# A change to a kernel

A Trainium2 kernel in raw Bass. Each change is traced through the code before it is run; then its result is given, and at the end why.

## The inputs

The reference program's inputs, by name, type and shape:

~~~text
L0_attn_inputs: float32 [1, 2048, 1024]
L0_attn_conv_w: float32 [3, 1024, 768]
L0_attn_conv_b: float32 [768]
L0_attn_wq: float32 [256, 16, 64]
L0_attn_bq: float32 [16, 64]
L0_attn_wk: float32 [256, 16, 64]
L0_attn_bk: float32 [16, 64]
L0_attn_wv: float32 [256, 16, 64]
L0_attn_bv: float32 [16, 64]
L0_attn_wo: float32 [16, 64, 256]
L0_attn_bo: float32 [256]
L0_attn_proj_w: float32 [256, 1024]
L0_attn_proj_b: float32 [1024]
L0_ffn_weight: float32 [1024, 1024]
L0_ffn_bias: float32 [1024]
L0_ffn_gate_w: float32 [8, 1024]
L0_ffn_in_channel_scale: float32 [8, 1024]
L0_ffn_out_channel_scale: float32 [8, 1024]
~~~

## The kernel

This version passes the check below. Parts that the changes do not touch are left out, as marked.

~~~python
from collections import namedtuple
from contextlib import ExitStack
import concourse.bass as bass
from concourse import mybir
F32 = mybir.dt.float32
F32R = mybir.dt.float32r
ALU = mybir.AluOpType
ACT = mybir.ActivationFunctionType
AX = mybir.AxisListType
P = 128
T = 2048
D = 1024
KD = D // P
E = 8
QROWS = 32
W = 256
WC = W // P
NCH = 3 * WC
TAPS = 3
H = 16
DH = 64
HE = H * DH
KH = HE // P
EPS = 1e-5
MASKED = -8e9
SCALE = 0.125
HALF = 512
FTOK = 256
FT = FTOK // P
NG = T // FTOK
PIECES = [[], [0], [1], [2, 3]]
def wait(eng, sem, value):
    if not isinstance(value, int) or value > 0:
        eng.wait_ge(sem, value)
def group_loop(eng, body):
    for g in range(NG):
        body(g, g % 2)
def first_round(g):
    return isinstance(g, int) and g == 0
def early(g):
    return isinstance(g, int) and g < 2
def late(g):
    return isinstance(g, int) and g == NG - 1
def exists(g):
    return not isinstance(g, int) or 0 <= g < NG
def halves(cols):
    middle = (cols.start + cols.stop) // 2
    return slice(cols.start, middle), slice(middle, cols.stop)
SET_UP = ("first_loaded", "gate_loaded", "bias_loaded", "scales_loaded", "rows_zeroed", "adder_scales", "bias_halved", "w_signed",
          "w_loaded0", "w_loaded1", "w_loaded2", "w_loaded3")
# ... lines 51 to 58 left out
def feed_forward(nc, sems, set_up, turn, src, dst, w_t, bias, gate_t, ics, ocs, ident, X, conv, sb, banks):
    tag = f"f{turn + 1}"
    def sem(name):
        return sems.enter_context(nc.semaphore(f"{tag}_{name}"))
# ... lines 63 to 123 left out
    def by_two(g):
        return isinstance(g, int) and g >= NG - 2
    def normed_bank(g, c):
        return p_t if by_two(g) and c % 2 else p_n
    def normed_planes(g, c):
        return normed_bank(g, c)[:].rearrange("p (k s m) -> p k s m", k=4, s=4)
    def plane_part(g, c, planes):
        return Xp[:, c % 2 * 4:c % 2 * 4 + 4, planes, bass.ds(g * (FTOK // 4) + (c // 2 * 32 + 1), 32)]
    def scale_bank(g, k):
        if first_round(g):
            return (p_s[:, 0, :], p_s[:, 1, :], p_n[:], p_t[:])[k % 4]
        return p_s[:, k % 2, :]
    def sync(sp):
        def load_x(g, p):
            if isinstance(g, int) and g in (2, 3):
                sp.wait_ge(t_full, 4 * g - 4)
            sp.dma_start(xin[:, p], srcv[g]).then_inc(x_loaded[p], 16)
        def load_tiles():
            sp.dma_start(xin[:, 0, 0, :], srcv[0][:, 0, :]).then_inc(first_loaded, 16)
            sp.dma_start(xin[:, 0, 1, :], srcv[0][:, 1, :]).then_inc(x_loaded[0], 16)
        def load_gate():
            sp.wait_ge(rows_zeroed, 1 + 2 * turn)
            sp.dma_start(gateT[:, 0:KD * E].rearrange("p (k e) -> p k e", e=E),
                         gate_t.rearrange("(k p) e -> p k e", p=P)).then_inc(gate_loaded, 16)
        def load_scales():
            sp.wait_ge(rows_zeroed, 2 + 2 * turn)
            for q in range(4):
                for rows, scales in zip(scale_rows, (ics, ocs)):
                    sp.dma_start(rows[32 * q:32 * q + E, :], scales).then_inc(scales_loaded, 16)
        def load_w(s):
            sp.dma_start(w_raw[:, 2 * s:2 * s + 2, :], wv[s]).then_inc(w_loaded[s], 16)
        def load_bias():
            sp.dma_start(hbias[:], bias.partition_broadcast(P)).then_inc(bias_loaded, 16)
        def load_res(g, t):
            if first_round(g):
                sp.wait_ge(adder_scales, 9 + 9 * turn)
            sp.dma_start(res[:, t, :], srcv[g][:, t, :]).then_inc(res_loaded[t], 16)
        def store(g, p):
            sp.wait_ge(y_done, 4 * g + 4)
            sp.dma_start(dstv[g], y[:, p]).then_inc(y_stored[p], 16)
# ... lines 164 to 178 left out
        def stored():
            for count in y_stored:
                sp.wait_ge(count, 16 * (NG // 2) + 1)
        return SyncSteps(load_x, load_tiles, load_gate, load_scales, load_w, load_bias, load_res, store, stored, body)
    def pool(pool):
        def zero_gate():
            pool.memset(gateT[:], 0.0).then_inc(rows_zeroed, 1)
        def zero_scales():
            pool.memset(scale_rows[0], 0.0)
            pool.memset(scale_rows[1], 0.0).then_inc(rows_zeroed, 1)
        def set_half():
            pool.memset(minus_half[:], -0.5).then_inc(consts, 1)
        def zero_routing():
            pool.memset(rt4[:], 0.0).then_inc(consts, 1)
            if X is not None:
                pool.memset(Xp[:, :, :, 0:1], 0.0).then_inc(consts, 1)
                pool.memset(Xp[:, :, :, ROW - 1:ROW], 0.0).then_inc(consts, 1)
        def halve_bias():
            pool.wait_ge(bias_loaded, 16 + 16 * turn)
            for half in halves(slice(0, D)):
                for part in halves(half):
                    last = pool.tensor_scalar(hbias[:, part], hbias[:, part], 0.5, None, ALU.mult)
            last.then_inc(bias_halved, 1)
        def power(g):
            if first_round(g):
                pool.wait_ge(consts, 1)
            wait(pool, x_normed, g)
            pool.wait_ge(ln_var, g + 1)
            pool.tensor_tensor(rstd[:], vpe[:], minus_half[:], ALU.pow).then_inc(ln_rstd, 1)
        def differences(g):
            quads = bass.ds(g * (FTOK // 4) + 1, FTOK // 4)
            pool.wait_ge(n_copied, 4 * g + 5)
            for to, of in ((2, 0), (3, 1)):
                for k in (slice(0, KD // 2), slice(KD // 2, KD)):
                    last = pool.tensor_tensor(Xp[:, k, to, quads], Xp[:, k, to, quads], Xp[:, k, of, quads], ALU.subtract)
            last.then_inc(differenced, 1)
        def body(g, p):
# ... lines 216 to 219 left out
            for q in range(4):
                t, h = q // 2, slice(q % 2 * HALF, q % 2 * HALF + HALF)
                pool.wait_ge(res_loaded[t], 16 * g + 16)
                for part in halves(h):
# ... lines 224 to 244 left out
    def vector(dve):
        def start():
            started = y_stored + ([n_full, n_copied, n_rstd, y_normed] if X is not None else [])
            for n, count in enumerate(started):
                dve.memset(start_cells[:, n:n + 1], 0.0).then_inc(count, 1)
        def constants():
            dve.tensor_reduce(four_to_one[:], ident[:].rearrange("p (q r) -> p r q", q=4)[:, 0:E, :], AX.X, ALU.add).then_inc(adder_scales, 1)
            for q in range(4):
                dve.memset(minus_low[32 * q:32 * q + 32, :], -1.0 if q % 2 else 0.0).then_inc(adder_scales, 1)
# ... lines 254 to 266 left out
        def mean_var(g):
            dve.wait_ge(ln_stats, g + 1)
            dve.memset(wait_cell[:], 0.0)
            for t in range(FT):
                last = dve.bn_aggr(mv[:, t, :], st6[:, t])
            last.then_inc(ln_mean, 1)
            dve.wait_ge(ln_mean, g + 1)
            wait(dve, ln_rstd, g)
            dve.tensor_scalar(vpe[:], mv[:, :, 1], EPS, None, ALU.add).then_inc(ln_var, 1)
        def stats(g, p):
            for t in range(FT):
                tile_stats(g, p, t)
            mean_var(g)
        def normalise_tile(g, p, t):
            dve.wait_ge(ln_rstd, g + 1)
            done = dve.tensor_scalar(xin[:, p, t, :], xin[:, p, t, :], mv[:, t, 0:1], rstd[:, t:t + 1], ALU.subtract, ALU.mult)
            if t == FT - 1:
                done.then_inc(x_normed, 1)
        def normalise(g, p):
            for t in range(FT):
                normalise_tile(g, p, t)
        def scale_parts(n):
            rows, high, out = scale_rows[n], rounded[n], (ics3, ocs3)[n]
            dve.wait_ge(consts, 2)
            dve.wait_ge(adder_scales, 5 + 2 * n + 9 * turn)
            dve.wait_ge(scales_loaded, 128 + 128 * turn)
            dve.tensor_copy(high[:], rows).then_inc(adder_scales, 1)
            dve.wait_ge(adder_scales, 6 + 2 * n + 9 * turn)
            dve.scalar_tensor_tensor(out[:], high[:].bitcast(F32), minus_low[:, 0:1], rows, ALU.mult,
                                     ALU.add).then_inc(adder_scales, 1)
        def softmax_begin(g):
            log = p_r[:, 0:FT * E].rearrange("p (t e) -> p t e", t=FT)
            dve.wait_ge(lt_full, g + 1)
            wait(dve, r_full, g)
            dve.tensor_reduce(r_max[:], log, AX.X, ALU.max).then_inc(sm_step, 1)
            dve.wait_ge(sm_step, 6 * g + 1)
            dve.tensor_tensor(r_exp[:], log, r_max[:].unsqueeze(2).broadcast_to([P, FT, E]),
                              ALU.subtract).then_inc(sm_step, 1)
        def softmax_end(g):
# ... lines 306 to 309 left out
            dve.wait_ge(sm_step, 6 * g + 4)
            dve.tensor_tensor(r_exp[:], r_exp[:], r_max[:].unsqueeze(2).broadcast_to([P, FT, E]),
                              ALU.mult).then_inc(sm_step, 1)
            dve.wait_ge(sm_step, 6 * g + 5)
            dve.tensor_copy(r_hi[:], r_exp[:]).then_inc(sm_step, 1)
# ... lines 315 to 320 left out
        def softmax(g):
            softmax_begin(g)
            softmax_end(g)
        def scale(g, p, k):
            bank = scale_bank(g, k)
            dve.wait_ge(s_full, 8 * g + k + 1)
            dve.tensor_tensor(bank[:, FTOK:HALF], xT[p][:, k, :], bank[:, 0:FTOK], ALU.mult).then_inc(scaled, 1)
        def low(g, p, k):
            dve.wait_ge(hi_done, 8 * g + k + 1)
            wait(dve, m_full, 4 * g - 4)
            dve.tensor_tensor(a_lo[p][:, k, :], scale_bank(g, k)[:, FTOK:HALF], a_hi[p][:, k, :].bitcast(F32),
                              ALU.subtract).then_inc(lo_done, 1)
        def out_stats(g, p, t):
            dve.wait_ge(y_done, 4 * g + 2 * t + 2)
            if t == 0:
                wait(dve, y_normed, g + 1)
            for h in range(2):
                last = dve.bn_stats(nst6[:, t, h, :], y[:, p, t, h * HALF:h * HALF + HALF])
            if t == FT - 1:
                last.then_inc(n_stats, 1)
        def out_mean_var(g):
            dve.wait_ge(n_stats, g + 1)
            dve.memset(wait_cell[:], 0.0)
            for t in range(FT):
                last = dve.bn_aggr(nmv[:, t, :], nst6[:, t])
            last.then_inc(n_mean, 1)
            dve.wait_ge(n_mean, g + 1)
            wait(dve, n_rstd, g + 1)
            dve.tensor_scalar(nvpe[:], nmv[:, :, 1], EPS, None, ALU.add).then_inc(n_var, 1)
        def out_normalise(g, p, t):
            dve.wait_ge(n_rstd, g + 2)
            dve.wait_ge(y_stored[p], 8 * (g - p) + 17)
            done = dve.tensor_scalar(y[:, p, t, :], y[:, p, t, :], nmv[:, t, 0:1], nrstd[:, t:t + 1],
                                     ALU.subtract, ALU.mult)
            if t == FT - 1:
                done.then_inc(y_normed, 1)
        def last_stats(t):
            g, p = NG - 1, (NG - 1) % 2
# ... lines 359 to 369 left out
        def last_normalise(t):
            dve.wait_ge(n_rstd, NG + t + 1)
            dve.tensor_scalar(res[:, t, :], y[:, (NG - 1) % 2, t, :], nmv[:, t, 0:1], nrstd[:, t:t + 1],
                              ALU.subtract, ALU.mult).then_inc(y_normed, 1)
        def difference(g, c):
            dve.wait_ge(n_copied, 4 * g + c + 2)
            dve.tensor_tensor(plane_part(g, c, slice(2, 4)), normed_planes(g, c)[:, :, 2:4, :], plane_part(g, c, slice(0, 2)),
                              ALU.subtract).then_inc(n_differenced, 1)
        def body(g, p):
            for q in range(4):
# ... lines 380 to 432 left out
                dve.tensor_tensor(y[:, p, q // 2, q % 2 * HALF:q % 2 * HALF + HALF], p_m[:, q % 2, :],
                                  oscale[:, q % 2, :], ALU.mult).then_inc(m_scaled, 1)
        return VectorSteps(start, constants, tile_stats, mean_var, stats, normalise_tile, normalise, scale_parts,
                           softmax_begin, softmax_end, softmax, scale, low, None if X is None else last_stats, None if X is None else last_normalise,
                           None if X is None else difference, body)
    def scalar(act):
        def copy_t(g, p, q):
            act.wait_ge(t_full, 4 * g + q + 1)
            wait(act, scaled, 8 * g - 16 + 2 * q + 2)
            bank = p_n if early(g) and q % 2 else p_t
            act.copy(xT[p][:, 2 * q:2 * q + 2, :], bank[:].rearrange("p (k t) -> p k t", k=2)).then_inc(t_copied, 1)
        def copy_logits(g):
            act.wait_ge(l_full, g + 1)
            act.copy(logT[:], p_r[:, 0:FTOK]).then_inc(l_copied, 1)
        def exponent(g):
            act.wait_ge(sm_step, 6 * g + 2)
            act.activation(r_exp[:], r_exp[:], ACT.Exp).then_inc(sm_exp, 1)
        def copy_routing(g, p):
            act.wait_ge(r_full, g + 1)
            act.copy(rT[:, p, :], p_r[:, 0:FTOK]).then_inc(r_copied, 1)
        def high(g, p, k):
            act.wait_ge(scaled, 8 * g + k + 1)
            wait(act, m_full, 4 * g - 4)
            act.copy(a_hi[p][:, k, :], scale_bank(g, k)[:, FTOK:HALF]).then_inc(hi_done, 1)
        def sign_w(k):
            act.wait_ge(w_loaded[k // 2], 16 + 16 * turn)
            act.activation(wsign[:, k, :], w_raw[:, k, :], ACT.Sign).then_inc(w_signed, 1)
        def copy_normed(g, c):
            act.wait_ge(n_full, 4 * g + c + 2)
            planes = slice(0, 2) if by_two(g) else slice(0, 4)
            act.copy(plane_part(g, c, planes), normed_planes(g, c)[:, :, planes, :]).then_inc(n_copied, 1)
        def body(g, p):
# ... lines 465 to 493 left out
    def tensor(pe):
# ... lines 495 to 507 left out
        def logits(g, p):
            if first_round(g):
                pe.wait_ge(gate_loaded, 16 + 16 * turn)
            pe.wait_ge(t_copied, 4 * g + 4)
            wait(pe, r_copied, g)
            for k in range(KD):
                rows = slice(QROWS * (k % 4), QROWS * (k % 4) + QROWS)
                last = pe.matmul(p_r[rows, 0:FTOK], gateT[:, k * E:k * E + QROWS], xT[p][:, k, :], start=(k < 4), stop=(k >= KD - 4))
            last.then_inc(l_full, 1)
        def logits_back(g):
            if first_round(g):
                pe.wait_ge(adder_scales, 1 + 9 * turn)
            pe.wait_ge(l_copied, g + 1)
            for t in range(FT):
                last = pe.matmul(p_r[:, t * E:t * E + E], logT[:, t * P:t * P + P], four_to_one[:], start=True, stop=True)
            last.then_inc(lt_full, 1)
        def routing(g):
            pe.wait_ge(routing_ready, g + 1)
            for t in range(FT):
                last = pe.transpose(p_r[:, t * P:t * P + P], rt4[:, t, :], ident[:])
            last.then_inc(r_full, 1)
        def in_scale(g, p, k):
            pe.wait_ge(r_copied, g + 1)
            if first_round(g) and k == 0:
                pe.wait_ge(adder_scales, 7 + 9 * turn)
            if not first_round(g):
                wait(pe, lo_done, 8 * g + k - 1)
            elif k >= 2:
                wait(pe, lo_done, k - 3)
                pe.wait_ge(t_copied, 8)
            pe.matmul(scale_bank(g, k)[:, 0:FTOK], ics3[:, k * P:k * P + P], rT[:, p, :],
                      start=True, stop=True).then_inc(s_full, 1)
        def out_scale(g, p, q):
            wait(pe, o_copied, 4 * g + q)
            if first_round(g) and q == 0:
                pe.wait_ge(adder_scales, 9 + 9 * turn)
            pe.matmul(p_o[:], rT[:, p, q // 2 * P:q // 2 * P + P], ocs3[:, q % 2 * HALF:q % 2 * HALF + HALF],
                      start=True, stop=True).then_inc(o_full, 1)
# ... lines 546 to 612 left out
def first_phase(nc, block, sems, set_up, x, x1, w_t, bias, gate_t, ics, ocs, ident, X, conv, conv_banks):
    with ExitStack() as ctx:
        def sb(name, shape, dt=F32):
            if name == "w_raw":
                return nc.alloc_sbuf_tensor_at("f1_w_raw", shape, dt, offset=conv.at)
            return ctx.enter_context(nc.sbuf_tensor(f"f1_{name}", shape, dt))
        def ps(name, shape):
            return ctx.enter_context(nc.psum_tensor(f"f1_{name}", shape, F32))
# ... lines 621 to 646 left out
        def _(pool):
            f = first.pool(pool)
            f.zero_gate()
            f.zero_scales()
            f.set_half()
            f.zero_routing()
            f.power(0)
            f.power(1)
            f.power(2)
            f.halve_bias()
            group_loop(pool, f.body)
# ... lines 658 to 747 left out
ROW = QUADS4 + 2
KQ = KD // 2
STAGES = 3
RING = 3
PAIRS = STAGES * NCH * 2
ENTRIES = 2 * PAIRS
UNITS_C = STAGES * NCH
EARLY = (NG - 2) * (FTOK // 4)
def by_tile(planes):
    return planes.rearrange("p s (t m) -> p t s m", t=GT)
class Convolution:
    def __init__(self, nc, sems, at, conv_w):
        def sem(name):
            return sems.enter_context(nc.semaphore(f"c_{name}"))
        def sb(name, shape, dt=F32, offset=None):
            size = 4
            for n in shape[1:]:
                size *= n
            if offset is None:
                offset = self.end
                self.end += -(-size // 32) * 32
            return nc.alloc_sbuf_tensor_at(f"c_{name}", shape, dt, offset=offset)
# ... lines 770 to 791 left out
    def first_split_high(self, act, c):
        act.wait_ge(self.chunk_used, 16 * (UNITS_C - 1) + c // KQ * 8 + c % KQ + 1)
        act.wait_ge(self.first_taken, 2 * NCH + c + 1)
        act.wait_ge(self.y_final, c + 1)
        tokens = by_tile(self.Y[:, c, :, 0:GTOK // 4])
        act.copy(self.xs[0][:, c, :].rearrange("p (t s m) -> p t s m", t=GT, s=4), tokens).then_inc(self.xs_hi, 1)
    def first_split_low(self, dve, c):
        high, low = (x[:, c, :].rearrange("p (t s m) -> p t s m", t=GT, s=4) for x in self.xs)
        tokens = by_tile(self.Y[:, c, :, 0:GTOK // 4])
        dve.wait_ge(self.xs_hi, c + 1)
        dve.tensor_tensor(low, tokens, high.bitcast(F32), ALU.subtract).then_inc(self.xs_lo, 1)
    def used(self, i):
        return 8 * (i // 2 + 1) if i < 4 else 4 * (i + 1)
    def half(self, i):
        slot, part = ((0, 0), (1, 0), (0, 1), (1, 1), (2, 0), (2, 1))[i % (2 * RING)]
        return self.ring_f[:, slot, part, :]
    def slot_free(self, i):
        last = 2 * PAIRS // STAGES
        return self.used(last - (4, 3, 1)[i - last] if i < last + RING else i - RING)
    def first_data(self, dve, Xp, ks, cols):
        quads = slice(cols.start + 1, cols.stop + 1)
        for f in range(2):
            dve.scalar_tensor_tensor(self.vf[:, f, ks, cols], Xp[:, ks, 2, quads], -2.0 if f else 2.0, Xp[:, ks, 3, quads],
                                     ALU.mult, ALU.add).then_inc(self.data_ready, ks.stop - ks.start)
    def early_data(self, dve, Xp, pair):
        self.first_data(dve, Xp, slice(2 * pair, 2 * pair + 2), slice(0, EARLY))
    def late_data(self, dve, Xp, half):
        self.first_data(dve, Xp, slice(KQ * half, KQ * half + KQ), slice(EARLY, QUADS4))
    def early_product(self, pe, out, k, f):
        i, q = k // KQ * 2 + f, k % KQ
        pe.wait_ge(self.filter_ready, i + 1)
        pe.wait_ge(self.data_ready, k // 2 * 4 + 2 * f + 2)
        pe.matmul(out, self.half(i)[:, q * P:q * P + P], self.vf[:, f, k, 0:EARLY], start=k == 0, stop=k == KD - 1)
    def load(self, sp, n):
        j, c, h = n // (2 * NCH), n // 2 % NCH, n % 2
        if 2 <= n < 2 * NCH + 2 or n >= 4 * NCH + 2:
            sp.wait_ge(self.filter_ready, 2 * (n - 2) + 2)
        elif n >= 2 * NCH + 2:
            sp.wait_ge(self.sum_made, 2 * (n - 2 - 2 * NCH) + 2)
        taps = slice(0, TAPS, 1 if j < 2 else 2)
        sp.dma_start(self.raw[:, h, taps, :], self.conv_w[c, h, :, taps, :]).then_inc(self.raw_loaded[h], 16)
    def outer_scale(self, act, n):
        h = n % 2
        act.wait_ge(self.raw_loaded[h], 16 * (n // 2) + 16)
        act.mul(self.raw[:, h, 2, :], self.raw[:, h, 2, :], 4.0).then_inc(self.outer_scaled, 1)
    def outer_sum(self, pool, n):
        h = n % 2
        if n < 2 * NCH:
            pool.wait_ge(self.outer_scaled, n + 1)
        else:
            pool.wait_ge(self.raw_loaded[h], 16 * (n // 2) + 16)
        for part in halves(slice(0, KQ * P)):
            last = pool.tensor_tensor(self.raw[:, h, 0, part], self.raw[:, h, 0, part], self.raw[:, h, 2, part], ALU.add)
        last.then_inc(self.outer_made, 1)
    def first_filter(self, dve, n, f):
        i, h = 2 * n + f, n % 2
        dve.wait_ge(self.outer_made, n + 1)
        if i >= 2 * RING:
            dve.wait_ge(self.chunk_used, self.used(i - 2 * RING))
        dve.scalar_tensor_tensor(self.half(i), self.raw[:, h, 1, :], -2.0 if f else 2.0, self.raw[:, h, 0, :],
                                 ALU.mult, ALU.add).then_inc(self.filter_ready, 1)
def conv_phase(nc, block, sems, conv, conv_b, Yd, X, attention_weights, x_room, biases, p_m, first):
    def sem(name):
        return sems.enter_context(nc.semaphore(f"c_{name}"))
# ... lines 856 to 866 left out
    with ExitStack() as ctx:
        p_u = ctx.enter_context(nc.psum_tensor("c_p_u", [P, 4, QUADS4], F32))
# ... lines 869 to 871 left out
        def plane(k, s, first=1):
            return Xp[:, k, s, first:first + QUADS4]
        def refill(r):
            return 4 * (r // 8) + r % 4, r // 4 % 2
# ... lines 876 to 898 left out
        def _(pool):
            def shift(k):
                wait(pool, plane_step, 7 * k - 5)
                for part in halves(slice(0, QUADS4)):
                    last = pool.tensor_tensor(room[:, 0, part], plane(k, 3, 0)[:, part], plane(k, 1, 0)[:, part], ALU.add)
                last.then_inc(shifted, 1)
                wait(pool, plane_step, 7 * k - 3)
                for part in halves(slice(0, QUADS4)):
                    last = pool.tensor_tensor(room[:, 1, part], plane(k, 0, 2)[:, part], plane(k, 0)[:, part], ALU.subtract)
                last.then_inc(shifted, 1)
# ... lines 909 to 918 left out
            def high(n, f):
                i, h = 2 * n + f, n % 2
                if n < 4 * NCH:
                    act.wait_ge(sum_made, i - 4 * NCH + 1)
                    source = p_u[:, 2 * h + f, :]
                else:
                    act.wait_ge(raw_loaded[h], 16 * (n // 2) + 16)
                    source = raw[:, h, 2 * f, :]
                act.wait_ge(chunk_used, conv.slot_free(i))
                act.copy(ring[:, i % RING, 0, :], source).then_inc(filter_high, 1)
            def second_high(k):
                act.wait_ge(plane_step, 7 * k + 7)
                act.copy(vh[:, 0, k, :], plane(k, 0)).then_inc(data_hi, 1)
                act.copy(vh[:, 1, k, :], plane(k, 3)).then_inc(data_hi, 1)
            def third_high(r):
                k, f = refill(r)
                act.wait_ge(chunk_used, 16 * (2 * NCH - 1) + r + 1)
                act.copy(vh[:, f, k, :], plane(k, 1 + f)).then_inc(data_hi, 1)
            def take_second(n):
                act.wait_ge(chunk_used, 16 * n + 16)
                wait(act, first_taken, n)
                act.mul(room[:, 2], p_m[:, n % 2, 1, :], 1.0 / 24).then_inc(second_taken, 1)
# ... lines 941 to 1001 left out
        def _(dve):
            def planes(k):
                done = 7 * k
                p0, p1, r, w = (plane(k, s) for s in range(4))
                dve.wait_ge(data_ready, 16 + 8 * (k // KQ) + 8)
                dve.wait_ge(shifted, 2 * k + 2)
                wait(dve, plane_step, done)
                dve.scalar_tensor_tensor(p_u[:, 0, :], p1, -3.0, w, ALU.mult, ALU.add).then_inc(plane_step, 1)
                dve.scalar_tensor_tensor(p_u[:, 1, :], room[:, 0], 4.0, w, ALU.mult, ALU.add).then_inc(plane_step, 1)
                dve.scalar_tensor_tensor(p0, p0, -3.0, r, ALU.mult, ALU.add).then_inc(plane_step, 1)
                dve.scalar_tensor_tensor(r, r, -5.0, room[:, 1], ALU.mult, ALU.add).then_inc(plane_step, 1)
                dve.wait_ge(plane_step, done + 2)
                dve.scalar_tensor_tensor(p1, p1, -4.0, p_u[:, 1, :], ALU.mult, ALU.add).then_inc(plane_step, 1)
                dve.wait_ge(plane_step, done + 3)
                dve.tensor_tensor(w, p_u[:, 0, :], p0, ALU.subtract).then_inc(plane_step, 1)
                dve.tensor_tensor(p0, p_u[:, 0, :], p0, ALU.add).then_inc(plane_step, 1)
            def sums(n):
                h = n % 2
                dve.wait_ge(outer_made, n + 1)
                if n < 2 * NCH + 2:
                    dve.wait_ge(plane_step, 7 * KD)
                else:
                    dve.wait_ge(filter_ready, 2 * n - 2)
                dve.tensor_tensor(p_u[:, 2 * h, :], raw[:, h, 0, :], raw[:, h, 1, :], ALU.add).then_inc(sum_made, 1)
                dve.tensor_tensor(p_u[:, 2 * h + 1, :], raw[:, h, 0, :], raw[:, h, 1, :], ALU.subtract).then_inc(sum_made, 1)
            def finish(n, f):
                i, h = 2 * n + f, n % 2
                if n < 2 * NCH:
                    conv.first_filter(dve, n, f)
                else:
                    dve.wait_ge(filter_high, i - 4 * NCH + 1)
                    source = p_u[:, 2 * h + f, :] if n < 4 * NCH else raw[:, h, 2 * f, :]
                    dve.tensor_tensor(ring[:, i % RING, 1, :], source, ring[:, i % RING, 0, :].bitcast(F32),
                                      ALU.subtract).then_inc(filter_ready, 1)
            def second_low(r):
                k, f = refill(r)
                dve.wait_ge(data_hi, 2 * k + f + 1)
                dve.wait_ge(chunk_used, 16 * (NCH - 1) + r + 1)
                dve.tensor_tensor(vl[:, f, k, :], plane(k, 3 * f), vh[:, f, k, :].bitcast(F32), ALU.subtract).then_inc(data_ready, 1)
            def third_low(r):
                k, f = refill(r)
                dve.wait_ge(data_hi, 16 + r + 1)
                dve.tensor_tensor(vl[:, f, k, :], plane(k, 1 + f), vh[:, f, k, :].bitcast(F32), ALU.subtract).then_inc(data_ready, 1)
            def add(n):
                j, c = n // NCH, n % NCH
                first, second = p_m[:, n % 2, 0, :], p_m[:, n % 2, 1, :]
                if j == 0:
                    dve.wait_ge(second_taken, n + 1)
                    dve.scalar_tensor_tensor(Y[:, c, 0], first, 1.0 / 24, room[:, 2], ALU.mult, ALU.add)
                    dve.scalar_tensor_tensor(Y[:, c, 3], first, 1.0 / 24, room[:, 2], ALU.mult, ALU.subtract).then_inc(first_taken, 1)
                if j == 1:
                    dve.wait_ge(second_taken, n + 1)
                    dve.scalar_tensor_tensor(second, first, -1.0 / 6, room[:, 1], ALU.mult, ALU.subtract).then_inc(y_added, 1)
                    dve.scalar_tensor_tensor(first, first, -1.0 / 6, room[:, 0], ALU.mult, ALU.add).then_inc(y_added, 1)
                    dve.wait_ge(y_scaled, c + 1)
                    dve.wait_ge(y_added, 5 * c + 1)
# ... lines 1058 to 1062 left out
                if j == 2:
                    dve.wait_ge(chunk_used, 16 * n + 16)
                    dve.wait_ge(y_added, 5 * c + 5)
                    dve.scalar_tensor_tensor(Y[:, c, 0], first, 0.25, Y[:, c, 0], ALU.mult, ALU.add).then_inc(first_taken, 1)
                    dve.tensor_tensor(Y[:, c, 3], second, Y[:, c, 3], ALU.add).then_inc(y_final, 1)
            for n in range(2, 2 * NCH):
# ... lines 1069 to 1072 left out
                if n - 2 < KD:
                    planes(n - 2)
            sums(2 * NCH)
            for r in range(8):
                second_low(r)
            finish(2 * NCH, 0)
            sums(2 * NCH + 1)
            for r in range(8, 12):
                second_low(r)
# ... lines 1082 to 1087 left out
            finish(2 * NCH + 1, 1)
            sums(2 * NCH + 2)
            for n in range(2 * NCH + 2, 4 * NCH):
                if n + 1 < 4 * NCH:
                    sums(n + 1)
                finish(n, 0)
                if n % 2:
# ... lines 1095 to 1119 left out
        def _(pe):
            def bank_taken(n, f):
                if n < 2:
                    return
                if f == 0:
                    pe.wait_ge(first_taken, n - 1)
                elif n - 2 < NCH:
                    pe.wait_ge(second_taken, n - 1)
                elif n - 2 < 2 * NCH:
                    pe.wait_ge(first_taken, n - 1)
                else:
                    pe.wait_ge(y_final, n - 2 - 2 * NCH + 1)
            def product(n, h, f, q):
                j, c = n // NCH, n % NCH
                i, k = 4 * n + 2 * h + f, KQ * h + q
                slot, cols = i % RING, slice(q * P, q * P + P)
                start, stop = h == 0 and q == 0, h == 1 and q == KQ - 1
                if q == 0:
                    pe.wait_ge(filter_ready, i + 1)
                if c == 0:
                    pe.wait_ge(data_ready, 16 * (j + 1) + 8 * h + 4 * f + (q + 1 if j else KQ))
                out = p_m[:, n % 2, f, :]
                if j == 0:
                    quads = slice(0 if c else EARLY, QUADS4)
                    last = pe.matmul(out[:, quads], conv.half(i)[:, cols], vf[:, f, k, quads], start=start, stop=stop)
                else:
                    pe.matmul(out, ring[:, slot, 0, cols], vh[:, f, k, :], start=start, stop=False)
                    pe.matmul(out, ring[:, slot, 0, cols], vl[:, f, k, :], start=False, stop=False)
                    last = pe.matmul(out, ring[:, slot, 1, cols], vh[:, f, k, :], start=False, stop=stop)
                last.then_inc(chunk_used, 1)
            for n in range(UNITS_C):
                for h in range(2):
                    if n == 0:
                        for q in range(KQ):
                            for f in range(2):
                                product(n, h, f, q)
                    else:
                        for f in range(2):
                            if h == 0:
                                bank_taken(n, f)
                            for q in range(KQ):
                                product(n, h, f, q)
GT = 4
GTOK = GT * P
AG = T // GTOK
QUADS = H // 4
UNITS = QUADS * GT
SLOTS = 4
T_LAG, V_LAG = 3, 4
ROUNDS = UNITS + V_LAG
WEIGHTS = ("wq", "wk", "wv", "wo")
def general(first, last):
    rounds = [[] for _ in range(ROUNDS)]
    for u in range(4 * QUADS - 4):
        rounds[u].append(("qk", 0, u + 4 + (0, 1, -1, 0)[u % 4]))
    if first:
        for n in range(GT):
            rounds[n].append(("v", 0, GT + n))
    else:
        for n, u in enumerate((1, 3, 5, 7, 12, 13, 14, 15) if last else (1, 3, 5, 7, 9, 11, 12, 13)):
            rounds[u].append(("proj", -1, n))
    after = [("wo", 0, m) for m in range(WC)]
    if not last:
        for n, part in enumerate((0, 2, 1, 3)):
            rounds[14 + n].append(("qk", 1, part))
        rounds[ROUNDS - 1].append(("v", 1, 0))
        after = [("v", 1, n) for n in range(1, 2 * GT)] + after
    return rounds, after
BEFORE = [("qk", 0, part) for part in range(4)] + [("v", 0, n) for n in range(GT)]
AFTER = [("proj", 0, n) for n in range(2 * GT)]
TAKES_FIRST = (0, 2, 4, 6, 8, 10, 14, 15)
LOW_ROUNDS = (8, 12, 16, 19)
SPLIT_ROUNDS = (9, 10, 11, 12, 14, 15)
def flat(first, last):
    rounds, after = general(first, last)
    return sum(rounds, []) + after
def number(g, first, last, step):
    start = len(BEFORE) if first else len(BEFORE) + len(flat(True, False)) + len(flat(False, False)) * (g - 1)
    return start + flat(first, last).index(step)
SECOND_AT = dict(wsign=0, w_raw=0, xin=4 * 4 * ROW * 4, y=6 * 4 * ROW * 4)
SECOND_FROM_CONV = dict(xT0=0, ics_hi=12288, rt4=16384, ocs_hi=20480, rT=24576, logT=26624, xT1=32768, ocs3=61440, ocs_raw=61440, a_hi0=65536, ics3=73728, ics_raw=73728,
                        a_lo0=77824, res=112640, oscale=120832, hbias=124928, a_hi1=129024, a_lo1=137216)
SECOND_SMALL = 94368
def attention_phase(nc, block, sems, conv, Yd, x1, x2, x_room, x_at, wp, bp, ident, second_phase):
    def sem(name):
        return sems.enter_context(nc.semaphore(f"a_{name}"))
    proj_loaded, mask_made = sem("proj_loaded"), sem("mask_made")
    wp_hi, wp_lo = sem("wp_hi"), sem("wp_lo")
    y_loaded = [sem(f"y_loaded{s}") for s in range(2)]
    xs_hi, xs_lo = conv.xs_hi, conv.xs_lo
    gen_full = sem("gen_full")
    q_ready, k_ready, v_ready = sem("q_ready"), sem("k_ready"), sem("v_ready")
    s_full, s_masked, s_max, s_bias, exp_done = sem("s_full"), sem("s_masked"), sem("s_max"), sem("s_bias"), sem("exp_done")
    sum_inverted, probs_ready = sem("sum_inverted"), sem("probs_ready")
    pt_full, pt_copied, pv_done = sem("pt_full"), sem("pt_copied"), sem("pv_done")
    o_hi, o_lo = sem("o_hi"), sem("o_lo")
    oo_hi, oo_lo = sem("oo_hi"), sem("oo_lo")
    x_loaded, x_biased, x_summed, x_stored = ([sem(f"{n}{t}") for t in range(GT)] for n in ("x_loaded", "x_biased", "x_summed", "x_stored"))
    x1v = x1.rearrange("(g t m s) d -> g t s m d", s=4, m=P // 4, t=GT)
    x2v = x2.rearrange("(g t m s) d -> g t s m d", s=4, m=P // 4, t=GT)
    plane_rows = [slice(32 * s, 32 * s + 32) for s in range(4)]
    with ExitStack() as ctx:
        def sb(name, shape, offset, dt=F32):
            return nc.alloc_sbuf_tensor_at(f"a_{name}", shape, dt, offset=conv.at + offset)
        def ps(name, shape):
            return ctx.enter_context(nc.psum_tensor(f"a_{name}", shape, F32))
        hi, lo = {}, {}
        for n, name in enumerate(WEIGHTS):
            for part, w in enumerate((hi, lo)):
                w[name] = x_room[:, 2 * n + part, 0:WC * HE].rearrange("p (c n) -> p c n", c=KH if name == "wo" else WC)
        xs = conv.xs
        oo = [x[:, 2 * WC:NCH, :] for x in xs]
        q = sb("q", [P, 2, 2, GTOK], 12288)
        kk = sb("kk", [P, 2, 2, GTOK], 20480)
        bps = sb("bps", [P, D], 28672)
        v = sb("v", [P, GT, HE], 45056)
        s = sb("s", [P, SLOTS, 4, P], 65536)
        yc = sb("yc", [P, 2, 4, GTOK // 4], 73728)
        pt = sb("pt", [P, SLOTS, 4, P], 77824)
        residual = sb("residual", [P, 2, D], 86016)
        nmx = sb("nmx", [P, SLOTS, 4], 94208)
        sums = sb("sums", [P, SLOTS, 4], 94272)
        start_cells = sb("start_cells", [P, 2], 94336)
        wp_raw = sb("wp_raw", [P, WC, D], 96256)
        lo["wp"] = sb("wp_lo", [P, WC, D], 96256, F32R)
        hi["wp"] = sb("wp_hi", [P, WC, D], 104448, F32R)
        oT = [sb("oT_hi", [P, KH, GTOK], 112640, F32R), sb("oT_lo", [P, KH, GTOK], 129024, F32R)]
        small = conv.end - conv.at
        bqs, bks, bvs, bos = conv.bqs, conv.bks, conv.bvs, conv.bos
        mask = sb("mask", [P, P], small + 128)
        order = conv.room[:, 2, QUADS4 - P:QUADS4]
# ... lines 1251 to 1253 left out
        def second_sb(name, shape, dt=F32):
            if name in SECOND_AT:
                offset = x_at + SECOND_AT[name]
            elif name in SECOND_FROM_CONV:
                offset = conv.at + SECOND_FROM_CONV[name]
            else:
                offset, size = small_at[0], 4
                for n in shape[1:]:
                    size *= n
                small_at[0] += -(-size // 32) * 32
                assert small_at[0] <= conv.at + 96256
            return nc.alloc_sbuf_tensor_at(f"f2_{name}", shape, dt, offset=offset)
        second = second_phase(second_sb, (p_s[:, 0, :], p_s[:, 1, :], p_t[:, 0, :], p_t[:, 1, :], p_o, p_g))
        Yp = Yd.rearrange("c p (s m) -> c p s m", s=4)
        def tokens(c):
            return by_tile(yc[:, c % 2])
        def place(g, t):
            n, before = (t, 0 if t >= 2 else 2 * g) if isinstance(g, int) and g == AG - 1 else (t % 2, 2 * g + t // 2)
            return n, residual[:, n, :] if n < 2 else v[:, n, :], before
        def parts(tensors):
            (lh, ll), (rh, rl) = tensors
            return ((lh, rh), (lh, rl), (ll, rh))
        def groups(eng, body):
            body(0, True, False)
            with eng.Fori(1, AG - 1) as g:
                body(g, False, False)
            body(AG - 1, False, True)
# ... lines 1281 to 1283 left out
            def load_y(g, c):
                sp.wait_ge(xs_lo, NCH * g + c - 1)
                sp.dma_start(yc[:, c % 2], Yp[c, :, :, bass.ds(g * (GTOK // 4), GTOK // 4)]).then_inc(y_loaded[c % 2], 16)
            def load_x(g, t):
                n, room, before = place(g, t)
                if n < 2:
                    sp.wait_ge(x_stored[n], 64 * before + 1)
                for s, rows in enumerate(plane_rows):
                    sp.dma_start(room[rows, :], x1v[g, t, s]).then_inc(x_loaded[n], 16)
            def store_x(g, t):
                n, room, before = place(g, t)
                sp.wait_ge(x_summed[n], 2 * before + 2)
                for s, rows in enumerate(plane_rows):
                    sp.dma_start(x2v[g, t, s], room[rows, :]).then_inc(x_stored[n], 16)
# ... lines 1298 to 1337 left out
                    store_x(g - 1, 3)
                if last:
                    load_x(g, 1)
            groups(sp, body)
            sp.wait_ge(pv_done, UNITS * AG)
            load_x(AG - 1, 2)
            load_x(AG - 1, 3)
            s2.load_x(2, 0)
            sp.wait_ge(gen_full, number(AG - 1, False, True, ("wo", 0, WC - 1)) + 1)
            s2.load_bias()
            for t in range(FT):
                s2.load_res(0, t)
            s2.load_x(3, 1)
            for t in range(GT):
                store_x(AG - 1, t)
            for t in range(GT):
                n, _, before = place(AG - 1, t)
                sp.wait_ge(x_stored[n], 64 * (before + 1) + (n < 2))
            group_loop(sp, s2.body)
            s2.store(NG - 1, (NG - 1) % 2)
            s2.stored()
        @block.gpsimd
        def _(pool):
            s2 = second.pool(pool)
            pool.wait_ge(conv.first_taken, NCH)
            for a in range(4):
                rows = slice(32 * a, 32 * a + 32)
                wait(pool, mask_made, 3 * a)
                pool.memset(order[:], 0.0).then_inc(mask_made, 1)
                pool.wait_ge(mask_made, 3 * a + 1)
                pool.affine_select(out=order[:].rearrange("p (s m) -> p s m", s=4), in_=order[:].rearrange("p (s m) -> p s m", s=4),
                                   compare_op=ALU.is_ge, fill=MASKED, base=-(P - 1) * a,
                                   pattern=[[-1, 4], [-4, P // 4]], channel_multiplier=4).then_inc(mask_made, 1)
                pool.wait_ge(mask_made, 3 * a + 2)
                pool.tensor_copy(mask[rows, :], order[rows, :]).then_inc(mask_made, 1)
            pool.wait_ge(proj_loaded, 2 * 16)
            def split_low(g, c):
                pool.wait_ge(xs_hi, NCH * g + c + 1)
                high, low = (x[:, c, :].rearrange("p (t s m) -> p t s m", t=GT, s=4) for x in xs)
                for t in (slice(0, GT // 2), slice(GT // 2, GT)):
                    last = pool.tensor_tensor(low[:, t], tokens(c)[:, t], high.bitcast(F32)[:, t], ALU.subtract)
                last.then_inc(xs_lo, 1)
            def add_bias(g, t):
                n, room, before = place(g, t)
                pool.wait_ge(x_loaded[n], 64 * before + 64)
                for half in halves(slice(0, D)):
                    for part in halves(half):
                        last = pool.tensor_tensor(room[:, part], room[:, part], bps[:, part], ALU.add)
                last.then_inc(x_biased[n], 1)
            def body(g, first, last):
                if last:
                    s2.zero_gate()
                    pool.wait_ge(xs_lo, NCH * AG)
                    s2.zero_scales()
                if not first:
                    add_bias(g - 1, 0)
                    add_bias(g - 1, 1)
                for u in range(UNITS):
                    pool.wait_ge(sum_inverted, UNITS * g + u + 1)
                    r = u % SLOTS
                    pool.tensor_tensor(s[:, r], s[:, r], sums[:, r].unsqueeze(2).broadcast_to([P, 4, P]),
                                       ALU.mult).then_inc(probs_ready, 1)
                    for c in range(NCH):
                        if not last and u == SPLIT_ROUNDS[c]:
                            split_low(g + 1, c)
                    if not first and u == 5:
                        add_bias(g - 1, 2)
                    if not first and u == (12 if last else 9):
                        add_bias(g - 1, 3)
                    if last and u == 5:
                        s2.set_half()
                        s2.power(0)
                if last:
                    pool.wait_ge(s_full, UNITS * AG)
                    s2.zero_routing()
            groups(pool, body)
            add_bias(AG - 1, 0)
            add_bias(AG - 1, 1)
            s2.power(1)
            pool.wait_ge(gen_full, number(AG - 1, False, True, ("wo", 0, WC - 1)) + 1)
            add_bias(AG - 1, 2)
            s2.power(2)
            add_bias(AG - 1, 3)
            s2.halve_bias()
            group_loop(pool, s2.body)
        @block.scalar
        def _(act):
            s2 = second.scalar(act)
            def split_high(g, c):
                act.wait_ge(y_loaded[c % 2], 48 * g + 16 * (c // 2) - 32)
                act.copy(xs[0][:, c, :].rearrange("p (t s m) -> p t s m", t=GT, s=4), tokens(c)).then_inc(xs_hi, 1)
            def take(g, count, bank, step):
                what, offset, i = step
                p = p_g[:, bank, :]
                if what == "qk" and i % 2 == 0:
                    act.wait_ge(gen_full, count)
                    wait(act, s_full, UNITS * (g + offset) + 4 * (i // 4) - 4)
                    c = i // 2
                    act.activation(q[:, c // 2 % 2, c % 2, :], p, ACT.Identity, bias=bqs[:, c:c + 1]).then_inc(q_ready, 1)
                if what == "v":
                    act.wait_ge(gen_full, count)
                    wait(act, pv_done, UNITS * (g + offset))
                    act.copy(v[:, i // 2, i % 2 * HALF:i % 2 * HALF + HALF], p).then_inc(v_ready, 1)
                if what == "wo":
                    act.wait_ge(gen_full, count)
                    act.activation(oo[0][:, i, :], p, ACT.Identity, bias=bos[:, i:i + 1]).then_inc(oo_hi, 1)
            for c in range(NCH):
                conv.first_split_high(act, c)
            act.wait_ge(conv.attention_biases, 4 * 16)
            for n, step in enumerate(BEFORE):
                take(0, n + 1, n % 2, step)
            act.wait_ge(proj_loaded, 2 * 16)
            act.wait_ge(conv.y_stored, 16 * NCH)
            act.wait_ge(proj_loaded, 2 * 16)
            act.copy(hi["wp"][:], wp_raw[:]).then_inc(wp_hi, 1)
            def body(g, first, last):
                rounds, after = general(first, last)
                for u in range(ROUNDS):
                    if u in TAKES_FIRST:
                        for step in rounds[u]:
                            n = number(g, first, last, step)
                            take(g, n + 1, flat(first, last).index(step) % 2, step)
                    if u < UNITS:
                        act.wait_ge(s_bias, UNITS * g + u + 1)
                        r = u % SLOTS
                        for h in range(4):
                            done = act.activation(s[:, r, h, :], s[:, r, h, :], ACT.Exp, bias=nmx[:, r, h:h + 1],
                                                  scale=SCALE, accum_out=sums[:, r, h:h + 1])
                        done.then_inc(exp_done, 1)
                    if u not in TAKES_FIRST:
                        for step in rounds[u]:
                            n = number(g, first, last, step)
# ... lines 1470 to 1516 left out
        def _(dve):
# ... lines 1518 to 1545 left out
            def body(g, first, last):
                rounds, after = general(first, last)
                for u in range(ROUNDS):
                    if u < UNITS:
# ... lines 1550 to 1552 left out
                        dve.tensor_tensor(s[:, r], p_s[:, u % 2, :].rearrange("p (h t) -> p h t", h=4),
                                          mask[:].unsqueeze(1).broadcast_to([P, 4, P]), ALU.add).then_inc(s_masked, 1)
                        dve.wait_ge(s_masked, n + 1)
                        dve.tensor_reduce(sums[:, r], s[:, r], AX.X, ALU.max).then_inc(s_max, 1)
                        dve.wait_ge(s_max, n + 1)
                        dve.tensor_scalar(nmx[:, r], sums[:, r], -SCALE, None, ALU.mult).then_inc(s_bias, 1)
                    if 1 <= u <= UNITS:
                        n, r = UNITS * g + u - 1, (u - 1) % SLOTS
                        dve.wait_ge(exp_done, n + 1)
                        dve.reciprocal(sums[:, r], sums[:, r]).then_inc(sum_inverted, 1)
                    for step in rounds[u]:
                        n = number(g, first, last, step)
# ... lines 1565 to 1613 left out
        def _(pe):
            s2 = second.tensor(pe)
            def bank_taken(g, step):
                what, offset, i = step
                g = g + offset
                if what == "qk":
                    wait(pe, k_ready if i % 2 else q_ready, 2 * QUADS * g + i // 2 + 1)
                if what == "v":
                    wait(pe, v_ready, 2 * GT * g + i + 1)
                if what == "wo":
                    wait(pe, oo_lo, WC * g + i + 1)
                if what == "proj":
                    n, _, before = place(g, i // 2)
                    wait(pe, x_summed[n], 2 * before + i % 2 + 1)
            def product(g, bank, step):
                what, offset, i = step
                g = g + offset
                if what == "qk":
                    pe.wait_ge(xs_lo, NCH * g + (i % 2 + 1) * WC)
                    name, c0, out = ("wq", "wk")[i % 2], i % 2 * WC, slice(i // 2 * P, i // 2 * P + P)
                    pairs = [(a[:, c, out], b[:, c0 + c, :]) for c in range(WC) for a, b in parts(((hi[name], lo[name]), xs))]
                if what == "v":
                    pe.wait_ge(xs_lo, NCH * g + NCH)
                    tokens, cols = slice(i // 2 * P, i // 2 * P + P), slice(i % 2 * HALF, i % 2 * HALF + HALF)
                    pairs = [(a[:, 2 * WC + c, tokens], b[:, c, cols]) for c in range(WC) for a, b in parts((xs, (hi["wv"], lo["wv"])))]
                if what == "wo":
                    out = slice(i * P, i * P + P)
                    pairs = [(a[:, c, out], b[:, c, :]) for c in range(KH) for a, b in parts(((hi["wo"], lo["wo"]), oT))]
                if what == "proj":
                    pe.wait_ge(oo_lo, WC * g + WC)
                    tokens, cols = slice(i // 2 * P, i // 2 * P + P), slice(i % 2 * HALF, i % 2 * HALF + HALF)
                    pairs = [(a[:, c, tokens], b[:, c, cols]) for c in range(WC) for a, b in parts((oo, (hi["wp"], lo["wp"])))]
                for n, (a, b) in enumerate(pairs):
# ... lines 1647 to 1650 left out
            def body(g, first, last):
# ... lines 1652 to 1654 left out
                def general_product(step):
                    n = steps.index(step)
                    bank_taken(g, two_before[n])
                    product(g, n % 2, step)
                for u in range(ROUNDS):
                    if u < UNITS and u % 2 == 0:
# ... lines 1661 to 1665 left out
                        for b in range(4):
                            c, tokens = b // 2, slice((t0 + b % 2) * P, (t0 + b % 2) * P + P)
                            for i in range(2):
                                rows = slice(DH * i, DH * i + DH)
                                mm = pe.matmul(p_s[:, i, b * P:b * P + P], q[rows, quad % 2, c, tokens],
                                               kk[rows, quad % 2, c, tokens], start=True, stop=True)
# ... lines 1672 to 1674 left out
                    if T_LAG <= u < UNITS + T_LAG:
                        w = u - T_LAG
                        pe.wait_ge(probs_ready, UNITS * g + w + 1)
                        wait(pe, pt_copied, UNITS * g + w - 1)
                        for h in range(4):
# ... lines 1680 to 1733 left out
def macaron_kernel(nc, x, conv_w, conv_b, wq, bq, wk, bk, wv, bv, wo, bo, wp, bp, w_t, bias, gate_t, ics, ocs, out):
    x1 = nc.dram_tensor("x_after_ffn1", (T, D), F32).ap()
    x2 = nc.dram_tensor("x_after_attention", (T, D), F32).ap()
    conv_out = nc.dram_tensor("conv_out", (NCH, P, T), F32).ap()
    with ExitStack() as sems, ExitStack() as ctx:
        ident = ctx.enter_context(nc.sbuf_tensor("ident", [P, P], F32))
        zeroed = sems.enter_context(nc.semaphore("zeroed"))
        set_up = [sems.enter_context(nc.semaphore(f"f_{name}")) for name in SET_UP]
        with nc.Block() as block:
            @block.gpsimd
            def _(pool):
                pool.memset(ident[:], 0.0).then_inc(zeroed, 1)
                pool.wait_ge(zeroed, 1)
                pool.affine_select(out=ident[:], in_=ident[:], compare_op=ALU.not_equal, fill=1.0, base=0,
                                   pattern=[[-1, P]], channel_multiplier=1)
        x_at = nc.sbuf_base
        with nc.sbuf_tensor("X", [P, KD, 4 * ROW], F32) as X:
            x_room = nc.alloc_sbuf_tensor_at("x_room", [P, KD, 4 * ROW], F32R, offset=x_at)
            conv = Convolution(nc, sems, nc.sbuf_base, conv_w)
            def second_phase(sb, banks):
                return feed_forward(nc, sems, set_up, 1, x2, out, w_t, bias, gate_t, ics, ocs, ident, None, None, sb, banks)
            with nc.Block() as block:
                shared = ExitStack()
                conv_banks = shared.enter_context(nc.psum_tensor("c_p_m", [P, 2, 2, QUADS4], F32))
# ... lines 1758 to 1761 left out
def kernel(**inputs):
# ... lines 1763 to 1767 left out
    def chunked(w, n):
        return w.reshape(n, P, -1).transpose(1, 0, 2).reshape(P, -1)
    def columns(b):
        return b.reshape(-1, P).T
# ... lines 1772 to 1785 left out
    for name, value in laid.items():
        value = _np.ascontiguousarray(value)
        arrays[f"in_{name}_dram"] = value
        args.append(nc.dram_tensor(f"in_{name}_dram", value.shape, _mybir.dt.from_np(value.dtype), kind="ExternalInput").ap())
    args.append(nc.dram_tensor("out_0_dram", (T, D), _mybir.dt.float32, kind="ExternalOutput").ap())
# ... lines 1791 to 1794 left out
~~~

## The check

Each version is built for the chip and then run in the instruction-level simulator with its race detector on. The run must end, and the outputs must be finite and agree with the reference within bounds. A version can fail by a data race, a semaphore race, a deadlock, NaN or inf, wrong values, a read of memory that it has not written, or a refusal by the build. The simulator fills memory that was never written with NaN and refuses most reads of bytes that still belong to an earlier tile.

## Change 1, to the kernel above

~~~diff
--- before.py
+++ after.py
@@ -1187,7 +1187,7 @@
     return rounds, after
 BEFORE = [("qk", 0, part) for part in range(4)] + [("v", 0, n) for n in range(GT)]
 AFTER = [("proj", 0, n) for n in range(2 * GT)]
-TAKES_FIRST = (0, 2, 4, 6, 8, 10, 14, 15)
+TAKES_FIRST = (0, 1, 4, 5, 8, 9, 14, 15)
 LOW_ROUNDS = (8, 12, 16, 19)
 SPLIT_ROUNDS = (9, 10, 11, 12, 14, 15)
 def flat(first, last):
@@ -1395,8 +1395,10 @@
                 for u in range(UNITS):
                     pool.wait_ge(sum_inverted, UNITS * g + u + 1)
                     r = u % SLOTS
-                    pool.tensor_tensor(s[:, r], s[:, r], sums[:, r].unsqueeze(2).broadcast_to([P, 4, P]),
-                                       ALU.mult).then_inc(probs_ready, 1)
+                    for heads in (slice(0, 2), slice(2, 4)):
+                        done = pool.tensor_tensor(s[:, r, heads], s[:, r, heads], sums[:, r, heads].unsqueeze(2).broadcast_to([P, 2, P]),
+                                                  ALU.mult)
+                    done.then_inc(probs_ready, 1)
                     for c in range(NCH):
                         if not last and u == SPLIT_ROUNDS[c]:
                             split_low(g + 1, c)
~~~

### Trace

1. The diff, in order.
 - Hunk 1: `TAKES_FIRST` goes from (0, 2, 4, 6, 8, 10, 14, 15) to (0, 1, 4, 5, 8, 9, 14, 15). It decides in which rounds the scalar engine runs `take` before its exponentials; in the others `take` follows them. Semaphores touched: `gen_full`, `s_full`, `q_ready`, `v_ready`, `exp_done`, `s_bias`.
 - Hunk 2: the Pool multiply of `s[:, r]` by `sums[:, r]` becomes two multiplies over heads 0:2 and 2:4; only the second increments `probs_ready`.

2. Hunk 2, shapes. `s` is [P, SLOTS, 4, P]; `s[:, r, heads]` is [P, 2, P]. `sums` is [P, SLOTS, 4]; `sums[:, r, heads]` is [P, 2], `unsqueeze(2)` gives [P, 2, 1], and the broadcast gives [P, 2, P]. All three match. Operands are in SBUF, fp32, on Pool, as before. The two pieces cover heads 0 to 3 once each.

3. Hunk 2, completion. Does `probs_ready` on the second piece cover the first? The tensor engine waits `probs_ready, UNITS * g + w + 1` and then reads all four heads. The count stays one per round, so the constants hold. The Trainium skill's GPSIMD page says each Q7 core serves its own 16 partitions and takes instruction N+1 when its share of N is finished, and an instruction completes when all eight cores are done with writes drained. Each core thus finishes piece one before piece two, so completion of piece two implies piece one. The same file relies on this shape in `split_low` and `add_bias`, where only `last` increments. That closes it.

4. Hunk 2, neighbours. The pieces touch disjoint columns of `s` and neither reads the other's output. Both reads of `sums` follow `sum_inverted >= UNITS*g+u+1`, whose increment is on `reciprocal`. Reuse of `sums[:, r]` comes at u+4, by vector's `tensor_reduce`, following its write of `s[:, r]`; the guards stand in left-out lines but can only lean on `probs_ready` or a later semaphore, and both follow piece two. No second wait is lost.

5. Hunk 1, which steps move. Rounds leaving the first set: 2, 6, 10. Joining: 1, 5, 9. `general` places `("qk", 0, u + 4 + (0,1,-1,0)[u % 4])` for u 0 to 11: u=0→4, 1→6, 2→5, 3→7, 4→8, 5→10, 6→9, 7→11, 8→12, 9→14, 10→13, 11→15. `take` on scalar acts only for even i in "qk", so the real q takes are in rounds 0, 1, 4, 5, 8, 9. Rounds 2, 6, 10 hold odd parts, for which `take` does nothing on scalar. The new tuple matches the rounds having q takes.

6. Other steps in those rounds. First group: "v" in rounds 0 to 3 (i 4 to 7), so round 2's v take now follows its exponentials and round 1's precedes. Middle: proj in 1,3,5,...; scalar's `take` prints no "proj" branch, though part of that function may be left out only elsewhere. Last: proj in 1, 3, 5, 7, 12 to 15.

7. Does an earlier take in round 1 deadlock? `take` for i=6 waits `gen_full, count` and `s_full, UNITS*g + 4*(6//4) - 4` = UNITS*g + 0. That holds at once once the prior group is done. Round 5, i=10: 4*2-4 = 4, so `s_full >= 16g+4`; rounds 0 to 3 scores must be complete. Round 9, i=14: 4*3-4 = 8. At round 5 scalar has already passed `s_bias >= 16g+5`, which needs score 4, so 4 is met. At round 9 `s_bias` of 9 was passed.

8. Can `gen_full` for round 1 depend on exponentials of round 1? The tensor engine issues round u's general products in its round u. In round 1 before them: scores only for even u; the transposes start at u=3 (T_LAG) and wait `probs_ready` of w=u-3; the V_LAG stage is at odd u from u=5 with w=u-5. So at round 5 it needs `probs_ready` for w=2, needing exponential 2, done; at round 9, w=6, done. Scores printed for even u cover two rounds and lag-free; a slot wait on them reaches back only to finished work, as the first set before held rounds 4 and 8, where scores are issued.

9. `bank_taken` uses the step two before. For round 1 its banks come from steps of round 0 or the previous `after`; their takers are scalar (done in round 0 before) and vector. Vector's round 1 takes come after its `reciprocal` with `exp_done >= 16g+1` (exponential 0), already issued by scalar. Step two before the round-1 qk is in round 0 or 1; in group 0 the sequence is qk4, v4, qk6, v5: qk6 needs qk4 (scalar, round 0). v5 needs v4, scalar round 0. In the middle, qk4, qk6, proj0, qk5, qk7: proj0 in round 1 waits on qk4; qk5 waits on qk6.

10. Round 5, middle: qk10 follows qk8 and proj of round 3; two before is proj2? Order is qk7, proj1, qk8, qk10, so qk10 waits for `x_summed` on proj1, taken by vector in round 3, needing `exp_done` of round 2 only, `x_biased` from Pool: `add_bias(g-1, 0)` and 1 precede round 0. Round 9: qk11, proj3, qk12, qk14, waiting on proj3 (round 7, tile 1), biased likewise. In the last group proj at 1, 3, 5, 7 is the same.

11. The late first-group v in round 2: qk5 then v6, then round 3's qk7, v7. v7 waits on v6, taken by scalar after exponential 2; exponential 2 needs score 2, issued at or before tensor's round 2. Transposes in round 3 need `probs_ready` 1. No cycle. Order inside scalar across rounds is unchanged, so `q_ready` and `v_ready` still count in step order.

12. Q overwrite: q slot c//2%2 guard is the `s_full` wait, unmoved with the take. Closed.

13. Weighing: the riskiest places are the earlier takes in rounds 5 and 9, closed by the lagged `probs_ready` waits and `s_full` bound; and the single increment over two Pool pieces, closed by per-core order. The forecast is a pass.

Verdict before the run: it passes the check (chance of passing: 88 in 100).

### Result

The version passed the check. It also gave the right result on a Trainium2 chip.

## Why change 1 passed

A near version deadlocked:

~~~text
DeadlockException: Deadlock detected!
simulate(): machine quiescent with 25 timeline(s) still parked — deadlock:
  core 0 I-5311: parked on SemWait { wait: SyncWait { sync_type: semaphore, id: 126, ant_name: Some("c_xs_lo"), wait_mode: sem_ge_imm, wait_value: Some(7), wait_reg: None }, receive_overhead_ns: 0 }
  core 0 I-5725: parked on SemWait { wait: SyncWait { sync_type: semaphore, id: 228, ant_name: Some("f2_ln_var"), wait_mode: sem_ge_imm, wait_value: Some(1), wait_reg: None }, receive_overhead_ns: 35 }
[cut]
~~~

From that version to this one:

~~~diff
--- before.py
+++ after.py
@@ -1397,7 +1397,7 @@
                     r = u % SLOTS
                     for heads in (slice(0, 2), slice(2, 4)):
-                        last = pool.tensor_tensor(s[:, r, heads], s[:, r, heads], sums[:, r, heads].unsqueeze(2).broadcast_to([P, 2, P]),
+                        done = pool.tensor_tensor(s[:, r, heads], s[:, r, heads], sums[:, r, heads].unsqueeze(2).broadcast_to([P, 2, P]),
                                                   ALU.mult)
-                    last.then_inc(probs_ready, 1)
+                    done.then_inc(probs_ready, 1)
                     for c in range(NCH):
                         if not last and u == SPLIT_ROUNDS[c]:
~~~

The place most easily broken is a Python name in Pool's `body(g, first, last)`. The new loop binds a name for its instruction, and `last` is still read afterwards: `if not last and u == SPLIT_ROUNDS[c]` and `if last and u == 5`. This version writes `done = pool.tensor_tensor(...)`, which leaves the flag alone.

The near version wrote `last = ...`, so from the first round the flag was an instruction object, which counts as true. In group 0, at u = 5, Pool then emitted `s2.power(0)`, whose `pool.wait_ge(ln_var, g + 1)` is the parked wait on `f2_ln_var` for 1. `split_low` was never emitted, so `xs_lo` stayed at the 6 from `first_split_low`. The parked wait on `c_xs_lo` for 7 equals `load_y(1, 2)`: 6 + 2 - 1. The pairing of instruction ids with these lines is likely, as the message names only semaphores.

The split itself holds because both pieces run on Pool with the same partitions, so each core ends piece one before piece two and `done.then_inc(probs_ready, 1)` covers both. That order comes from the GPSIMD page of the Trainium skill; the name rule comes from the code. In hunk 1 the `s_full` wait of each moved q take asks only for scores already needed: in round 5 `s_full` 16g+4, after round 4 needed `s_bias` 16g+5. Each take also waits on `gen_full`, and that part rests on steps 8 to 10 and the passing run.

The trace in hindsight. Step 3 decided the increment and steps 5 to 11 the reordered takes. One sentence of step 9 is false outside group 0: the step two before the round-1 qk6 is then `("wo", 0, 1)` at the end of the previous group's `after`, not a step of round 0 or 1, as that step's own opening allows. The passing run shows no deadlock from it. The gap is the new name: no step asked whether `done` collides with a name `body` reads later, and that is exactly where the near version failed. Step 4 rested on left-out lines for the reuse of `s[:, r]` ("can only lean on"), step 8 on the left-out order inside the tensor engine's rounds and its V_LAG stage, and steps 9 and 10 on the vector engine's left-out takes. The passing run settles the deadlock doubts there for the simulator, and the right result on the chip is reported separately.

To carry over. When a split operation needs a variable for its last instruction, check that the name is not a parameter or flag the same function reads afterwards, since in a kernel builder this silently changes which instructions are emitted.
